# A change to a kernel

A Trainium2 kernel in raw Bass. Each change is traced through the code before it is run; then its result is given, and at the end why.

## The inputs

From the reference program:

~~~python
kernel_name = 'mk_seq_postln_d1_jaxref_r8_812c93'
~~~

The reference program's inputs, by name, type and shape:

~~~text
L0_attn_hidden_states: float32 [4, 256, 256]
L0_attn_W_in: float32 [10304, 256]
L0_attn_conv_w: float32 [6144, 4]
L0_attn_conv_b: float32 [6144]
L0_attn_dt_bias: float32 [64]
L0_attn_A_log: float32 [64]
L0_attn_D: float32 [64]
L0_attn_norm_weight: float32 [4096]
L0_attn_W_out: float32 [256, 4096]
L0_ffn_sim_matrix: float32 [256, 32]
L0_ffn_gates: float32 [32]
L0_ffn_w_q: float32 [32, 64, 256]
L0_ffn_w_k: float32 [32, 64, 256]
L0_ffn_w_v: float32 [32, 64, 256]
L0_ffn_o_weights: float32 [32, 64, 256]
~~~

## The kernel

This version passes the check below. Parts that the changes do not touch are left out, as marked.

~~~python
from contextlib import ExitStack
import concourse.bass as bass
from concourse import mybir
F32 = mybir.dt.float32
F32R = mybir.dt.float32r
BF16 = mybir.dt.bfloat16
ALU = mybir.AluOpType
ACT = mybir.ActivationFunctionType
AX_X = mybir.AxisListType.X
P = 128
BATCH, SEQ, DM = 4, 256, 256
TOK = BATCH * SEQ
NTT = TOK // P
KT = DM // P
HEADS, HD, NSTATE, GROUPS = 64, 64, 128, 8
HG = HEADS // GROUPS
PAIRS = HG // 2
GCH = HG * HD
XT = GCH // P
CONV_T = XT + 2
NT = CONV_T + XT
TAPS = 4
BLK = 3 * P
NPART = 3
HALF = TOK // 2
EPS = 1e-5
EXPERTS, EH = 32, 64
QUART = 4
EHQ = EH // QUART
TOPK = EXPERTS // 2
NEG = -3.4028234663852886e38
CONV_U = 2 * CONV_T
GATE_U = 2 * XT
UNITS = CONV_U + GATE_U
QS = BATCH * PAIRS
BESIDE = [
    [("x0", 1), ("u", 0)], [("x1", 1), ("u", 1)], [("s", 1)], [("u", 2)],
    [("x0", 2), ("u", 3)], [("x1", 2), ("u", 4)], [("s", 2)], [("u", 5)],
    [("x0", 3), ("u", 6)], [("x1", 3), ("u", 7)], [("s", 3)], [("u", 8), ("q", 0)],
    [("oa", 0), ("ob", 0)], [("u", 9), ("q", 1)], [("oa", 1), ("ob", 1)], [("q", 2)],
]
Y_BUF = [0, 1, 2, 0]
SPLIT_T = 5
SHIFTS = 4
BIG = 1e30
MISC = ([("x0", 0), ("x1", 0), ("s", 0)]
        + [use for step in BESIDE for use in step if use[0] not in ("u", "ob")] + [("oa", 2), ("q", 3), ("oa", 3)])
MISCS = len(MISC)
MISC_AT = {use: i for i, use in enumerate(MISC)}
DT_STEPS, CS_STEPS, SIM_STEPS = 5, 21, 23
V_SEQ, V_NORM, V_EXP, V_ROUTE = 2, 3, 20, 24
CS_FROM = 3
CONSTS = 11
def kernel_body(nc, xT, x_rows, w_in, w_dt, conv_wb, dt_bias, a_log, d_norm,
                          w_out, sim, gates, w_v, w_o, out):
    with ExitStack() as ctx:
        def sb(name, shape, dt=F32):
            return ctx.enter_context(nc.sbuf_tensor(name, shape, dt))
        def sem(name):
            return ctx.enter_context(nc.semaphore(name))
        cs_l_dram = nc.dram_tensor("cs_l_dram", (BATCH, NPART, HEADS, BLK), BF16, kind="Internal").ap()
        cs_s_dram = nc.dram_tensor("cs_s_dram", (BATCH, NPART, HEADS, SEQ), BF16, kind="Internal").ap()
        x_hi = sb("x_hi", [P, KT, TOK], F32R)
        x_lo = sb("x_lo", [P, KT, TOK], F32R)
        w_raw = sb("w_raw", [P, 4096])
        w_hi = sb("w_hi", [P, NT, KT, P], F32R)
        w_lo = sb("w_lo", [P, NT, KT, P], F32R)
        conv = [sb(f"conv{k}", [P, CONV_T * TOK]) for k in range(2)]
        gate = sb("gate", [P, XT * TOK])
        xdt = [sb(f"xdt{k}", [P, 2, GCH]) for k in range(2)]
        cs_l = [sb(f"cs_l{k}", [2 * NPART, HG, BLK], BF16) for k in range(2)]
        cs_s = [sb(f"cs_s{k}", [2 * NPART, HG, SEQ], BF16) for k in range(2)]
        mix_all = sb("mix_all", [P, 2, 2 * BLK])
        mix = [mix_all[:, k, :].rearrange("p (i c) -> p i c", i=2) for k in range(2)]
        score = [sb(f"score{k}", [P, BLK]) for k in range(2)]
        y_all = sb("y_all", [P, 3, XT * SEQ])
        y = [y_all[:, k, :].rearrange("p (j t) -> p j t", j=XT) for k in range(3)]
        shifted = [sb(f"shifted{k}", [P, HALF]) for k in range(SHIFTS)]
        squares = sb("squares", [P, XT, SEQ])
        sq_half = sb("sq_half", [P, 2, SEQ])
        sq_sum = [sb(f"sq_sum{k}", [P, SEQ]) for k in range(2)]
        wo_raw = sb("wo_raw", [P, XT, DM])
        wo_nw = sb("wo_nw", [P, XT, DM])
        acc = sb("acc", [P, NTT, DM])
        dt_tok = sb("dt_tok", [P, NTT, HEADS])
        ident = sb("ident", [P, P])
        ident_b = sb("ident_b", [P, P], BF16)
        above = sb("above", [P, P], BF16)
        ones = sb("ones", [P, P])
        taps_of = [sb(f"taps{k}", [P, CONV_T, TAPS + 1]) for k in range(2)]
        dnw = [sb(f"dnw{k}", [P, 2, XT]) for k in range(2)]
        dtb = sb("dtb", [HEADS, 1])
        alog = sb("alog", [HEADS, 1])
        neg_a = sb("neg_a", [HEADS, 1])
        wdt = sb("wdt", [P, KT, HEADS])
        var = [sb(f"var{k}", [P, 2]) for k in range(2)]
        rstd = [sb(f"rstd{k}", [P, 2]) for k in range(2)]
        mhalf = sb("mhalf", [P, 64])
        bns = sb("bns", [P, NTT, 6])
        bna = sb("bna", [P, NTT, 2])
        lnr = sb("lnr", [P, NTT])
        lnv = sb("lnv", [P, NTT])
        shift = sb("shift", [P, NTT // 2])
        simw = sb("simw", [P, KT, EXPERTS])
        simsq = sb("simsq", [P, KT, EXPERTS])
        sig = sb("sig", [BATCH, EXPERTS])
        small = sb("small", [BATCH, 24, EXPERTS])
        top = sb("top", [BATCH, 2, 8])
        seqT = sb("seqT", [P, KT, BATCH])
        seqsq = sb("seqsq", [P, KT, BATCH])
        quarter = sb("quarter", [P, QUART])
        route = sb("route", [P, 2, QUART, BATCH])
        def head_rows(t, k, w=TOK):
            return t[0:HEADS, k * TOK:k * TOK + w]
# ... lines 115 to 118 left out
        part_l = y_all[0:HEADS, :, :].rearrange("h k c -> h (k c)")[:, 0:BATCH * NPART * BLK // 2] \
            .bitcast(BF16).rearrange("h (b k l) -> h b k l", b=BATCH, k=NPART)
        neg_s = mix_all[0:HEADS, :, :].rearrange("h k c -> h (k c)")[:, 0:BATCH * NPART * SEQ // 2] \
            .bitcast(BF16).rearrange("h (b k l) -> h b k l", b=BATCH, k=NPART)
        x_raw = conv[0][:, (CONV_T - KT) * TOK:CONV_T * TOK].rearrange("p (k t) -> p k t", k=KT)
        wv_sb = conv[0][:, 0:4096].rearrange("p (h c) -> p h c", h=EHQ)
        wo_sb = w_raw[:, :].rearrange("p (h c) -> p h c", h=EHQ)
        x1T = conv[0][:, XT * TOK:(XT + KT) * TOK].rearrange("p (k t) -> p k t", k=KT)
        NB = EHQ * QUART * BATCH
        wvT = conv[1][:, 2048:2048 + KT * NB].rearrange("p (k h b) -> p k h b", k=KT, b=BATCH)
        woT = conv[1][:, 2560:2560 + KT * NB].rearrange("p (k h b) -> p k h b", k=KT, b=BATCH)
        wo_b = conv[1][0:EH, 3072:3072 + BATCH * DM].rearrange("h (b d) -> h b d", b=BATCH)
        comb = conv[1][0:EH, 4096:4096 + TOK].rearrange("h (b t) -> h b t", b=BATCH)
        x2 = gate[:, 0:NTT * DM].rearrange("p (t d) -> p t d", t=NTT)
        def bank(name):
            return ctx.enter_context(nc.psum_tensor(name, [P, 512], F32))
        proj = ctx.enter_context(nc.psum_tensor("proj", [P, 2, 512], F32))
        lmat = ctx.enter_context(nc.psum_tensor("lmat", [P, 2, 512], F32))
        yps = [bank("yps0"), bank("yps1")]
        misc = [bank("misc0"), bank("misc1")]
        x_loaded = sem("x_loaded")
        small_loaded = sem("small_loaded")
        w_loaded = sem("w_loaded")
        wo_loaded = sem("wo_loaded")
# ... lines 143 to 154 left out
        w_lo_done = sem("w_lo_done")
# ... lines 156 to 159 left out
        proj_ready = sem("proj_ready")
# ... lines 161 to 165 left out
        misc_ready = sem("misc_ready")
# ... lines 167 to 172 left out
        gated = sem("gated")
        sq_done = sem("sq_done")
        sqsum_done = sem("sqsum_done")
        var_done = sem("var_done")
        rstd_done = sem("rstd_done")
        wo_scaled = sem("wo_scaled")
        acc_done = sem("acc_done")
        tail_pe = sem("tail_pe")
        tail_v = sem("tail_v")
        tail_a = sem("tail_a")
        tail_p = sem("tail_p")
        wo_turned = sem("wo_turned")
        tap_step = sem("tap_step")
# ... lines 186 to 194 left out
        normed = sem("normed")
        def misc_no(g, kind, b):
            return g * MISCS + MISC_AT[(kind, b)]
        def misc_bank(kind, b):
            return misc[MISC_AT[(kind, b)] % 2]
        def unit_bank(n, u):
            if u < CONV_U and isinstance(n, int) and n == 0:
                return lmat[:, u % 2, :] if u % 4 >= 2 else proj[:, u % 2, :]
            return lmat[:, u - 2 * SPLIT_T, :] if 2 * SPLIT_T <= u < CONV_U else proj[:, u % 2, :]
        def pair_banks(q, last):
            return proj if last and q % 2 == 1 else lmat
        def x1_bank(b):
            return (proj if b < 2 else lmat)[:, b % 2, :]
        def conv_tile(k, j):
            return conv[k][:, j * TOK:(j + 1) * TOK]
        block = ctx.enter_context(nc.Block())
        @block.sync
        def _(sp):
# ... lines 213 to 217 left out
            sp.dma_start(sig[:, :], gates).then_inc(small_loaded, 16)
            sp.dma_start(w_raw[:, 0:NT * KT * P], w_in[0]).then_inc(w_loaded, 16)
            for k in range(2):
                sp.dma_start(taps_of[k][:, :, :], conv_wb[k]).then_inc(taps_loaded[k], 16)
            sp.dma_start(dnw[0][:, :, :], d_norm[0]).then_inc(dnw_loaded[0], 16)
            sp.dma_start(wo_raw[:, :, :], w_out[0]).then_inc(wo_loaded, 16)
            sp.dma_start(acc[:, :, :], x_rows).then_inc(acc_loaded, 16)
            sp.wait_ge(v_step, CS_STEPS)
            sp.dma_start(cs_l_dram.rearrange("b k h l -> h b k l"), part_l).then_inc(cs_stored, 16)
            sp.dma_start(cs_s_dram.rearrange("b k h l -> h b k l"), neg_s).then_inc(cs_stored, 16)
            sp.wait_ge(cs_stored, 2 * 16)
            sp.wait_ge(rows_set, 4)
            def load_cs(g, b):
                h = slice(HG * g, HG * g + HG) if isinstance(g, int) else bass.ds(HG * g, HG)
                sp.dma_start(cs_l[b % 2][0:NPART, :, :], cs_l_dram[b, :, h, :]).then_inc(cs_loaded[b % 2], 16)
                sp.dma_start(cs_s[b % 2][NPART:2 * NPART, :, :], cs_s_dram[b, :, h, :]) \
                    .then_inc(cs_loaded[b % 2], 16)
            load_cs(0, 0)
            sp.wait_ge(w_lo_done, 2)
            sp.dma_start(w_raw[:, 0:NT * KT * P], w_in[1]).then_inc(w_loaded, 16)
            load_cs(0, 1)
            def step(g, k, weights, next_group):
                def turn_cs(b):
                    if b < 2 or next_group:
                        sp.wait_ge(l_ready, QS * g + PAIRS * (b + 1))
                        if b < 2:
                            load_cs(g, b + 2)
                        else:
                            load_cs(g + 1, b - 2)
                turn_cs(0)
                if weights:
                    sp.wait_ge(conv_done, CONV_U * (g + 1))
                    sp.dma_start(taps_of[k][:, :, :], conv_wb[g + 2]).then_inc(taps_loaded[k], 16)
                    sp.wait_ge(w_lo_done, 2 * g + 4)
                    sp.dma_start(w_raw[:, 0:NT * KT * P], w_in[g + 2]).then_inc(w_loaded, 16)
                if next_group:
                    sp.wait_ge(gated, 1 + BATCH * g)
                    sp.dma_start(dnw[1 - k][:, :, :], d_norm[g + 1]).then_inc(dnw_loaded[1 - k], 16)
                    sp.wait_ge(wo_scaled, g + 1)
                    sp.dma_start(wo_raw[:, :, :], w_out[g + 1]).then_inc(wo_loaded, 16)
                for b in range(1, BATCH):
                    turn_cs(b)
            with sp.Fori(0, (GROUPS - 2) // 2) as i:
                step(2 * i, 0, True, True)
                step(2 * i + 1, 1, True, True)
            step(GROUPS - 2, 0, False, True)
            sp.wait_ge(gated, 1 + BATCH * (GROUPS - 1))
            for q in range(QUART):
                sp.dma_start(wv_sb[32 * q:32 * q + 32], w_v[:, EHQ * q:EHQ * (q + 1), :]).then_inc(experts_loaded, 16)
            sp.wait_ge(w_lo_done, 2 * GROUPS)
            for q in range(QUART):
                sp.dma_start(wo_sb[32 * q:32 * q + 32], w_o[:, EHQ * q:EHQ * (q + 1), :]).then_inc(experts_loaded, 16)
            step(GROUPS - 1, 1, False, False)
            out_rows = out.rearrange("b s d -> (b s) d").rearrange("(t p) d -> p t d", p=P)
            for t in range(NTT):
                if t < NTT // 2:
                    sp.wait_ge(normed_a, t + 1)
                else:
                    sp.wait_ge(normed, t - NTT // 2 + 1)
                sp.dma_start(out_rows[:, t, :], x2[:, t, :]).then_inc(out_stored, 16)
            sp.wait_ge(out_stored, 16 * NTT)
        @block.tensor
        def _(pe):
            def unit(n, u):
# ... lines 282 to 284 left out
                if u == 0:
                    pe.wait_ge(w_lo_done, 2 * n + 1)
                    if first:
                        pe.wait_ge(x_lo_done, KT)
                if u == 2 * SPLIT_T:
                    pe.wait_ge(w_lo_done, 2 * n + 2)
                if u < CONV_U and first:
                    if u >= 4:
# ... lines 293 to 309 left out
            def misc_wait(g, kind, b):
                pe.wait_ge(misc_free, misc_no(g, kind, b) + 1)
# ... lines 312 to 367 left out
            def sum_squares(g, b, signals=1):
                misc_wait(g, "q", b)
                pe.wait_ge(sqsum_done, BATCH * g + b + 1)
                for t in range(2):
                    mm = pe.matmul(misc_bank("q", b)[:, t:t + 1], lhsT=sq_sum[b % 2][:, t * P:(t + 1) * P],
                                   rhs=ones[:, 0:1], start=True, stop=True)
                mm.then_inc(misc_ready, signals)
            def project_out(g, b, t, signals=1):
                if t == 0:
                    misc_wait(g, "oa", b)
                    if b == 0:
                        pe.wait_ge(wo_scaled, g + 1)
                for j in range(XT):
                    mm = pe.matmul(misc_bank("oa", b)[:, t * DM:(t + 1) * DM],
                                   lhsT=y[Y_BUF[b]][:, j, t * P:(t + 1) * P], rhs=wo_nw[:, j, :],
                                   start=(j == 0), stop=(j == XT - 1))
                if t == 1 and signals:
                    mm.then_inc(misc_ready, signals)
            def turn_x1(b):
                pe.wait_ge(x1_normed, 2 * (b + 1))
                for t in range(2):
                    for k in range(KT):
                        mm = pe.transpose(x1_bank(b)[:, k * SEQ + t * P:k * SEQ + (t + 1) * P],
                                          acc[:, 2 * b + t, k * P:(k + 1) * P], ident[:, :])
                mm.then_inc(x1_turned, 1)
# ... lines 393 to 398 left out
            def step(g, k, project):
                for q in range(QS):
                    if q >= 1:
                        if project:
                            differences(g, q)
                        elif q + 1 < QS:
                            differences(g, q + 1, True)
                        mixed(g, q - 1)
                    elif not project:
                        differences(g, 1, True)
                    for what, i in BESIDE[q]:
                        if what == "u":
                            if project:
                                unit(g + 1, i)
                        elif what in ("x0", "x1"):
                            turn(g, k, i, int(what[1]))
                        elif what == "s":
                            scores(g, k, i)
                        elif what == "q":
                            sum_squares(g, i)
                        else:
                            project_out(g, i, ("oa", "ob").index(what))
                def units(first, count):
                    if project:
                        for u in range(first, first + count):
                            unit(g + 1, u)
                mixed(g, QS - 1)
                if not project:
                    project_out(g, BATCH - 2, 0)
                    project_out(g, BATCH - 2, 1)
                    turn_x1(0)
                    turn_x1(1)
                    pe.wait_ge(gated, 1 + BATCH * (g + 1))
                    project_out(g, BATCH - 1, 0)
                    project_out(g, BATCH - 1, 1, 0)
                    turn_x1(2)
                    sum_squares(g, BATCH - 1, 2)
                    turn_x1(3)
                    return
                units(2 * SPLIT_T, 1)
                project_out(g, BATCH - 2, 0)
                units(2 * SPLIT_T + 1, 1)
                project_out(g, BATCH - 2, 1)
                units(CONV_U, 3)
                sum_squares(g, BATCH - 1)
                units(CONV_U + 3, 1)
                project_out(g, BATCH - 1, 0)
                units(CONV_U + 4, 1)
                project_out(g, BATCH - 1, 1)
                units(CONV_U + 5, 2)
                if project:
                    open_group(g + 1, 1 - k)
# ... lines 451 to 526 left out
        def _(act):
            def split_hi(n, part):
                lo, hi = (0, SPLIT_T) if part == 0 else (SPLIT_T, NT)
                act.wait_ge(w_loaded, 16 * n + 16)
                if not (isinstance(n, int) and n == 0):
                    act.wait_ge(proj_ready, UNITS * n - (UNITS - 2 * SPLIT_T if part == 0 else 0))
                act.activation(w_hi[:, lo:hi, :, :].rearrange("p t k c -> p (t k c)"),
                               w_raw[:, lo * KT * P:hi * KT * P], ACT.Copy).then_inc(w_hi_done, 1)
            def first_tap(n, k, u, loads):
                j, half = u // 2, u % 2
                if u == 0 and not (isinstance(n, int) and n < 1):
                    act.wait_ge(gated, 1 + BATCH * (n - 1))
                if u == 0:
                    act.wait_ge(taps_loaded[k], 16 * (loads + 1))
                act.wait_ge(proj_ready, UNITS * n + u + 1)
                act.activation(conv_tile(k, j)[:, half * HALF:(half + 1) * HALF], unit_bank(n, u), ACT.Identity,
                               bias=taps_of[k][:, j, TAPS:TAPS + 1],
                               scale=taps_of[k][:, j, TAPS - 1:TAPS])
            def oldest_tap(n, k, u):
                if not (isinstance(n, int) and n == 0 and u < SHIFTS):
                    act.wait_ge(conv_done, CONV_U * n + u - SHIFTS + 1)
                j = u // 2
                src = unit_bank(n, u).rearrange("p (b t) -> p b t", t=SEQ)[:, :, 0:SEQ - TAPS + 1]
                dst = shifted[u % SHIFTS][:, :].rearrange("p (b t) -> p b t", t=SEQ)[:, :, TAPS - 1:SEQ]
                act.activation(dst, src, ACT.Identity, scale=taps_of[k][:, j, 0:1]).then_inc(old_tap, 1)
            def silu(n, k, i):
                act.wait_ge(conv_done, CONV_U * n + 2 * (i + 1))
                v = conv_tile(k, i)
                act.activation(v, v, ACT.Silu).then_inc(silu_done, 1)
            def gate_unit(n, u):
                half, j = u // XT, u % XT
                if j == 0:
                    if not (isinstance(n, int) and n == 0):
                        act.wait_ge(gated, 1 + BATCH * (n - 1) + 2 * half + 2)
                act.wait_ge(proj_ready, UNITS * n + CONV_U + u + 1)
                act.activation(gate[:, j * TOK + half * HALF:j * TOK + (half + 1) * HALF],
                               proj[:, u % 2, :], ACT.Silu).then_inc(gate_done, 1)
            def silus_and_gates(n, k):
                for u in range(GATE_U):
                    gate_unit(n, u)
                    if u < CONV_T:
                        silu(n, k, u)
            def square(g, b):
                act.wait_ge(gated, 1 + BATCH * g + b + 1)
                act.activation(squares[:, :, :], y[Y_BUF[b]][:, :, :], ACT.Square).then_inc(sq_done, 1)
            def step(turn, k, project, split):
                g = 2 * turn + k
                def units_of(q):
                    return [u for what, u in BESIDE[q] if what == "u" and project]
                def first_taps(q):
                    for u in units_of(q):
                        first_tap(g + 1, 1 - k, u, turn + k)
                def oldest_taps(q):
                    for u in units_of(q):
                        oldest_tap(g + 1, 1 - k, u)
                for q in range(QS):
                    b, p = q // PAIRS, q % PAIRS
                    if q >= 1:
                        first_taps(q - 1)
                    act.wait_ge(l_ready, QS * g + q + 1)
                    pair = pair_banks(q, not project)[:, :, 0:BLK]
                    act.activation(pair, pair, ACT.Exp, scale=-1.0).then_inc(exp_done, 1)
                    if q >= 1:
                        oldest_taps(q - 1)
                    if p == 2 and b >= 1:
                        square(g, b - 1)
                    if q == 3 and project:
                        split_hi(g + 1, 1)
                    if q == 15 and split:
                        split_hi(g + 2, 0)
                first_taps(QS - 1)
                oldest_taps(QS - 1)
                if project:
                    for u in range(2 * SPLIT_T, CONV_U):
                        first_tap(g + 1, 1 - k, u, turn + k)
                        oldest_tap(g + 1, 1 - k, u)
                        if u == 2 * SPLIT_T:
                            square(g, BATCH - 1)
                    silus_and_gates(g + 1, 1 - k)
                else:
                    square(g, BATCH - 1)
            act.wait_ge(x_loaded, 16)
            for k in range(KT):
                act.activation(x_hi[:, k, :], x_raw[:, k, :], ACT.Copy).then_inc(x_hi_done, 1)
            split_hi(0, 0)
            split_hi(0, 1)
            act.wait_ge(dt_ps, 2)
            act.wait_ge(small_loaded, 16 * 5)
# ... lines 615 to 622 left out
            act.activation(sp_abs, sp_abs, ACT.Ln, bias=1.0).then_inc(a_step, 1)
            act.activation(simsq[:, :, :], simw[:, :, :], ACT.Square).then_inc(a_step, 1)
            act.activation(sig[:, :], sig[:, :], ACT.Sigmoid).then_inc(a_step, 1)
            for u in range(CONV_U):
                first_tap(0, 0, u, 0)
                oldest_tap(0, 0, u)
            silus_and_gates(0, 0)
            split_hi(1, 0)
            with act.Fori(0, (GROUPS - 2) // 2) as i:
                step(i, 0, True, True)
                step(i, 1, True, True)
            step(GROUPS // 2 - 1, 0, True, False)
            step(GROUPS // 2 - 1, 1, False, False)
            for b in range(BATCH):
                act.wait_ge(x1_turned, b + 1)
                act.activation(x1T[:, :, b * SEQ:(b + 1) * SEQ], x1_bank(b).rearrange("p (k t) -> p k t", k=KT),
                               ACT.Copy).then_inc(x1_copied, 1)
            act.wait_ge(tail_v, V_EXP)
            act.activation(small[:, 9, :], small[:, 8, :], ACT.Exp).then_inc(a_step, 1)
# ... lines 642 to 644 left out
            for b in range(BATCH):
                act.wait_ge(tail_pe, 5 + b)
                act.activation(comb[:, b, :], proj[0:EH, b % 2, 0:SEQ], ACT.Copy).then_inc(tail_a, 1)
            act.wait_ge(final_shift, 1)
            for t in range(NTT // 2):
# ... lines 650 to 652 left out
        def _(dve):
# ... lines 654 to 658 left out
            def taps(n, k, u):
                j, half = u // 2, u % 2
                dve.wait_ge(old_tap, CONV_U * n + u + 1)
                src = unit_bank(n, u).rearrange("p (b t) -> p b t", t=SEQ)
                dst = conv_tile(k, j)[:, half * HALF:(half + 1) * HALF].rearrange("p (b t) -> p b t", t=SEQ)
                for s in range(1, TAPS - 1):
                    ins = dve.scalar_tensor_tensor(
                        out=dst[:, :, s:SEQ], in0=src[:, :, 0:SEQ - s], scalar=taps_of[k][:, j, TAPS - 1 - s:TAPS - s],
                        in1=dst[:, :, s:SEQ], op0=ALU.mult, op1=ALU.add)
                    if s < TAPS - 2:
                        ins.then_inc(tap_step, 1)
                        dve.wait_ge(tap_step, (TAPS - 3) * (CONV_U * n + u) + s)
                    else:
                        ins.then_inc(mid_taps, 1)
# ... lines 673 to 679 left out
            def take_score(g, b):
                dve.wait_ge(misc_ready, misc_no(g, "s", b) + 1)
                dve.tensor_copy(score[b % 2][:, :], misc_bank("s", b)[:, 0:BLK]).then_inc(misc_free, 1)
# ... lines 683 to 690 left out
            def take_y(g, k, q):
                b, p = q // PAIRS, q % PAIRS
                dve.wait_ge(y_ready, QS * g + q + 1)
                ins = dve.scalar_tensor_tensor(
                    out=y[Y_BUF[b]][:, p, :], in0=conv_tile(k, p)[:, b * SEQ:(b + 1) * SEQ], scalar=dnw[k][:, 0, p:p + 1],
                    in1=yps[q % 2][:, 0:SEQ], op0=ALU.mult, op1=ALU.add)
                ins.then_inc(y_free, 1)
            def take_var(g, b):
                dve.wait_ge(misc_ready, misc_no(g, "q", b) + 1)
                dve.tensor_scalar(var[b % 2][:, :], misc_bank("q", b)[:, 0:2], 1.0 / GCH, EPS,
                                  ALU.mult, ALU.add).then_inc(misc_free, 1)
            def take_out(g, b):
                dve.wait_ge(misc_ready, misc_no(g, "oa", b) + 1)
                dve.wait_ge(rstd_done, BATCH * g + b + 1)
                dve.wait_ge(acc_done, BATCH * g + b + 1)
                for t in range(2):
                    a = acc[:, 2 * b + t, :]
                    ins = dve.scalar_tensor_tensor(out=a, in0=misc_bank("oa", b)[:, t * DM:(t + 1) * DM],
                                                   scalar=rstd[b % 2][:, t:t + 1], in1=a,
                                                   op0=ALU.mult, op1=ALU.add)
                    ins.then_inc(acc_done if t == 0 else misc_free, 1)
            def x1_stats(b):
                g = GROUPS - 1
                dve.wait_ge(acc_done, BATCH * (g + 1) + b + 1)
                dve.wait_ge(misc_free, misc_no(g, "oa", b) + 3)
                for t in range(2 * b, 2 * b + 2):
                    dve.bn_stats(bns[:, t, :], acc[:, t, :]).then_inc(bn_step, 1)
                dve.wait_ge(bn_step, 4 * b + 2)
                for t in range(2 * b, 2 * b + 2):
                    dve.bn_aggr(bna[:, t, :], bns[:, t, :]).then_inc(bn_step, 1)
                dve.wait_ge(bn_step, 4 * b + 4)
                dve.tensor_scalar(lnv[:, 2 * b:2 * b + 2], bna[:, 2 * b:2 * b + 2, 1], EPS, None,
                                  ALU.add).then_inc(x1_var, 1)
            def x1_norm(b):
                dve.wait_ge(tail_p, 2 + b)
                for t in range(2 * b, 2 * b + 2):
                    dve.tensor_scalar(acc[:, t, :], acc[:, t, :], bna[:, t, 0:1], lnr[:, t:t + 1],
                                      ALU.subtract, ALU.mult).then_inc(x1_normed, 1)
            def x1_sum(b):
                dve.wait_ge(x1_copied, b + 1)
                dve.tensor_reduce(seqT[:, :, b], x1T[:, :, b * SEQ:(b + 1) * SEQ], AX_X, ALU.add) \
                    .then_inc(x1_summed, 1)
            def step(turn, k, project):
                g = 2 * turn + k
                dve.wait_ge(dnw_loaded[k], 16 * (turn + 1))
                def all_taps(q):
                    for what, u in BESIDE[q]:
                        if what == "u" and project:
                            taps(g + 1, 1 - k, u)
                def take(q):
                    for what, b in BESIDE[q]:
                        if what in ("x0", "x1"):
                            take_x(g, b, int(what[1]))
                        elif what == "s":
                            take_score(g, b)
                        elif what == "q":
                            take_var(g, b)
                        elif what == "ob":
                            take_out(g, b)
                for q in range(QS):
                    mixing(g, q, not project)
                    if q >= 1:
                        if ("ob", 0) in BESIDE[q - 1]:
                            take(q - 1)
                            take_y(g, k, q - 1)
                        else:
                            take_y(g, k, q - 1)
                            take(q - 1)
                        all_taps(q - 1)
                    if q == 14 and not project:
                        x1_stats(0)
                take_y(g, k, QS - 1)
                all_taps(QS - 1)
                take(QS - 1)
                if not project:
                    x1_stats(1)
                    x1_norm(0)
                    take_out(g, 2)
                    x1_norm(1)
                    x1_stats(2)
                    x1_sum(0)
                    x1_sum(1)
                    x1_norm(2)
                    take_var(g, 3)
                    take_out(g, 3)
                    x1_stats(3)
                    x1_norm(3)
                    x1_sum(2)
                    x1_sum(3)
                    return
                if project:
                    for u in range(2 * SPLIT_T, CONV_U):
                        taps(g + 1, 1 - k, u)
                take_out(g, BATCH - 2)
                take_var(g, BATCH - 1)
                take_out(g, BATCH - 1)
                if project:
                    open_group(g + 1)
            def open_group(g):
                take_x(g, 0, 0)
                take_x(g, 0, 1)
                take_score(g, 0)
            dve.memset(var[0][:, :], 0.0).then_inc(misc_free, 2)
            dve.memset(bns[:, :, :], 0.0).then_inc(acc_done, BATCH)
            dve.memset(mhalf[:, :], -0.5).then_inc(mix_done, 1)
            dve.memset(top[:, :, :], 0.0).then_inc(y_free, 2)
            chain(dve.memset(carry[:, :], 1.0))
# ... lines 798 to 822 left out
            def counted(ins):
                steps[0] += 1
                ins.then_inc(v_step, 1)
# ... lines 826 to 868 left out
            tv = [0]
            def tail(ins, wait=True):
                tv[0] += 1
                ins.then_inc(tail_v, 1)
                if wait:
                    dve.wait_ge(tail_v, tv[0])
# ... lines 875 to 877 left out
            assert tv[0] == V_SEQ
            dve.wait_ge(tail_pe, 1)
            dve.wait_ge(a_step, 7)
            tail(dve.tensor_copy(small[:, 0:2, :].rearrange("b a e -> b (a e)")[:, 0:33], yps[1][0:BATCH, 0:33]))
            assert tv[0] == V_NORM
            dve.wait_ge(tail_p, 2 + BATCH)
            tail(dve.scalar_tensor_tensor(out=small[:, 3, :], in0=small[:, 0, :], scalar=small[:, 23, 0:1],
                                          in1=small[:, 22, :], op0=ALU.mult, op1=ALU.mult))
            tail(dve.tensor_tensor(small[:, 3, :], small[:, 3, :], sig[:, :], ALU.subtract))
            tail(dve.tensor_scalar(small[:, 4, :], small[:, 3, :], 0.0, None, ALU.is_gt))
            tail(dve.tensor_reduce(small[:, 21, 0:1], small[:, 4, :], AX_X, ALU.max))
            tail(dve.tensor_scalar(small[:, 21, 1:2], small[:, 21, 0:1], -1.0, 1.0, ALU.mult, ALU.add))
            for r in range(TOPK // 8):
# ... lines 891 to 940 left out
            for t in range(NTT // 2, NTT):
                dve.tensor_scalar(x2[:, t, :], x2[:, t, :], bna[:, t, 0:1], lnr[:, t:t + 1],
                                  ALU.subtract, ALU.mult).then_inc(normed, 1)
        @block.gpsimd
        def _(pool):
            def split_lo(n, part):
                lo, hi = (0, SPLIT_T) if part == 0 else (SPLIT_T, NT)
                pool.wait_ge(w_hi_done, 2 * n + 1 + part)
                pool.tensor_tensor(w_lo[:, lo:hi, :, :].rearrange("p t k c -> p (t k c)"),
                                   w_raw[:, lo * KT * P:hi * KT * P],
                                   w_hi[:, lo:hi, :, :].rearrange("p t k c -> p (t k c)").bitcast(F32),
                                   ALU.subtract).then_inc(w_lo_done, 1)
            def scale_out_weights(g, k, loads):
                pool.wait_ge(dnw_loaded[k], 16 * (loads + 1))
                pool.wait_ge(wo_loaded, 16 * g + 16)
                pool.tensor_tensor(wo_nw[:, :, :], wo_raw[:, :, :],
                                   dnw[k][:, 1, :].unsqueeze(2).to_broadcast([P, XT, DM]),
                                   ALU.mult).then_inc(wo_scaled, 1)
            def add_oldest(n, k, u):
                j, half = u // 2, u % 2
                pool.wait_ge(mid_taps, CONV_U * n + u + 1)
                dst = conv_tile(k, j)[:, half * HALF:(half + 1) * HALF] \
                    .rearrange("p (b t) -> p b t", t=SEQ)[:, :, TAPS - 1:SEQ]
                src = shifted[u % SHIFTS][:, :].rearrange("p (b t) -> p b t", t=SEQ)[:, :, TAPS - 1:SEQ]
                pool.tensor_tensor(dst, dst, src, ALU.add).then_inc(conv_done, 1)
            def gate_y(g, b):
                pool.wait_ge(y_free, QS * g + PAIRS * (b + 1) + 2)
                if b % 2 == 0:
                    pool.wait_ge(gate_done, GATE_U * g + XT * (b // 2 + 1))
                gv = gate[:, :].rearrange("p (j t) -> p j t", j=XT)[:, :, b * SEQ:(b + 1) * SEQ]
                pool.tensor_tensor(y[Y_BUF[b]][:, :, :], y[Y_BUF[b]][:, :, :], gv, ALU.mult).then_inc(gated, 1)
            def sum_tiles(g, b):
                pool.wait_ge(sq_done, BATCH * g + b + 1)
                pool.tensor_tensor(sq_half[:, :, :], squares[:, 0:2, :], squares[:, 2:4, :], ALU.add) \
                    .then_inc(pool_step, 1)
                pool.wait_ge(pool_step, BATCH * g + b + 1)
                pool.tensor_tensor(sq_sum[b % 2][:, :], sq_half[:, 0, :], sq_half[:, 1, :], ALU.add).then_inc(sqsum_done, 1)
            def root(g, b):
                pool.wait_ge(misc_free, misc_no(g, "q", b) + 3)
                pool.tensor_tensor(rstd[b % 2][:, :], var[b % 2][:, :], mhalf[:, 0:2], ALU.pow) \
                    .then_inc(rstd_done, 1)
            def x1_root(b):
                pool.wait_ge(x1_var, b + 1)
                pool.tensor_tensor(lnr[:, 2 * b:2 * b + 2], lnv[:, 2 * b:2 * b + 2], mhalf[:, 0:2], ALU.pow) \
                    .then_inc(tail_p, 1)
            def step(turn, k, split, next_group):
                g = 2 * turn + k
                split_rest = not (k == 1 and not next_group)
                def add_units(units):
                    if split_rest:
                        for u in units:
                            add_oldest(g + 1, 1 - k, u)
                for q in range(1, QS):
                    b = q // PAIRS - 1
                    if q == 3 and split_rest:
                        split_lo(g + 1, 1)
                    if q % PAIRS == 0:
                        gate_y(g, b)
                    if q == 12:
                        root(g, 0)
                    if q == 14:
                        root(g, 1)
                    if q >= PAIRS and q % PAIRS == 2:
                        sum_tiles(g, b)
                    add_units([u for what, u in BESIDE[q - 1] if what == "u"])
                gate_y(g, BATCH - 1)
                root(g, BATCH - 2)
                if not split_rest:
                    x1_root(0)
                sum_tiles(g, BATCH - 1)
                if not split_rest:
                    x1_root(1)
                    x1_root(2)
                add_units(range(2 * SPLIT_T, CONV_U))
                if split:
                    split_lo(g + 2, 0)
                root(g, BATCH - 1)
                if next_group:
                    pool.wait_ge(misc_ready, misc_no(g, "oa", BATCH - 1) + 1)
                    scale_out_weights(g + 1, 1 - k, turn + k)
            pool.memset(ident[:, :], 0.0).then_inc(consts, 1)
            pool.memset(above[:, :], BIG).then_inc(consts, 1)
            pool.memset(ones[:, :], 1.0).then_inc(consts, 1)
            pool.memset(quarter[:, :], 0.0).then_inc(consts, 1)
            pool.memset(small[:, :, :], 0.0).then_inc(consts, 1)
# ... lines 1026 to 1036 left out
            pool.tensor_tensor(x_lo[:, 1, :], x_raw[:, 1, :], x_hi[:, 1, :].bitcast(F32), ALU.subtract) \
                .then_inc(x_lo_done, 1)
            pool.wait_ge(w_lo_done, 1)
            split_lo(0, 1)
            scale_out_weights(0, 0, 0)
            pool.memset(cs_l[1][:, :, :], 1.0).then_inc(rows_set, 1)
            pool.memset(sq_half[:, :, :], 0.0).then_inc(gated, 1)
            for u in range(CONV_U):
                add_oldest(0, 0, u)
# ... lines 1046 to 1050 left out
                step(i, 0, True, True)
                step(i, 1, True, True)
            step(GROUPS // 2 - 1, 0, False, True)
            step(GROUPS // 2 - 1, 1, False, False)
            x1_root(BATCH - 1)
            pool.wait_ge(tail_v, V_NORM)
            pool.tensor_tensor(small[:, 23, 0:1], small[:, 1, 0:1], mhalf[0:BATCH, 0:1], ALU.pow) \
                .then_inc(tail_p, 1)
            for half in range(2):
                pool.wait_ge(x2_done, half + 1)
                tiles = slice(half * NTT // 2, (half + 1) * NTT // 2)
                pool.tensor_tensor(lnr[:, tiles], lnv[:, tiles], mhalf[:, 0:NTT // 2], ALU.pow).then_inc(tail_p, 1)
def kernel(L0_attn_hidden_states, L0_attn_W_in, L0_attn_conv_w, L0_attn_conv_b, L0_attn_dt_bias, L0_attn_A_log,
           L0_attn_D, L0_attn_norm_weight, L0_attn_W_out, L0_ffn_sim_matrix, L0_ffn_gates, L0_ffn_w_q, L0_ffn_w_k,
# ... lines 1065 to 1072 left out
    def by_group(a, tiles):
        return a.reshape(GROUPS, tiles, P, *a.shape[1:])
# ... lines 1075 to 1080 left out
    arrays = {
# ... lines 1082 to 1091 left out
        "gates": np.tile(np.asarray(L0_ffn_gates).reshape(1, EXPERTS), (BATCH, 1)),
# ... lines 1093 to 1097 left out
    for name, a in arrays.items():
        arrays[name] = a = np.ascontiguousarray(a)
        args.append(nc.dram_tensor(name, a.shape, mybir.dt.from_np(a.dtype), kind="ExternalInput").ap())
    out = nc.dram_tensor("out", (BATCH, SEQ, DM), F32, kind="ExternalOutput").ap()
# ... lines 1102 to 1105 left out
~~~

## The check

Each version is built for the chip and then run in the instruction-level simulator with its race detector on. The run must end, and the outputs must be finite and agree with the reference within bounds. A version can fail by a data race, a semaphore race, a deadlock, NaN or inf, wrong values, a read of memory that it has not written, or a refusal by the build. The simulator fills memory that was never written with NaN and refuses most reads of bytes that still belong to an earlier tile. The race detector takes semaphore waits and drains, with what follows from them, as order. Queue order serves between TensorE's matmuls and transposes, except in the row-tile case below; on another engine it does not order a compute instruction's write after an earlier compute instruction's read, whatever the distance. It also counts as data races, when nothing orders them, two engines on one PSUM bank and 32-partition quadrant, reads included; two matmuls from different row tiles of one tiling mode into one bank and quadrant; and two Pool instructions in which different Q7 cores both read or both write the same 16 partitions, the cores being counted from each operand's start partition. A wait on an engine's compute instruction covers its earlier compute instructions. Most reads of SBUF or PSUM bytes last written under another tensor's name are refused, padding included.

## Change 1, to the kernel above

~~~diff
--- before.py
+++ after.py
@@ -39,6 +39,7 @@
     [("x0", 3), ("u", 6)], [("x1", 3), ("u", 7)], [("s", 3)], [("u", 8), ("q", 0)],
     [("oa", 0), ("ob", 0)], [("u", 9), ("q", 1)], [("oa", 1), ("ob", 1)], [("q", 2)],
 ]
+HIGH_AT = [7, 13, 15]
 Y_BUF = [0, 1, 2, 0]
 SPLIT_T = 5
 SHIFTS = 4
@@ -62,9 +63,10 @@
         cs_s_dram = nc.dram_tensor("cs_s_dram", (BATCH, NPART, HEADS, SEQ), BF16, kind="Internal").ap()
         x_hi = sb("x_hi", [P, KT, TOK], F32R)
         x_lo = sb("x_lo", [P, KT, TOK], F32R)
-        w_raw = sb("w_raw", [P, 4096])
-        w_hi = sb("w_hi", [P, NT, KT, P], F32R)
-        w_lo = sb("w_lo", [P, NT, KT, P], F32R)
+        w_raw = sb("w_raw", [P, NT * KT * P])
+        w_parts = sb("w_parts", [P, 2 * NT * KT * P], F32R)
+        w_hi, w_lo = (w_parts[:, k * NT * KT * P:(k + 1) * NT * KT * P]
+                      .rearrange("p (t k c) -> p t k c", t=NT, k=KT) for k in range(2))
         conv = [sb(f"conv{k}", [P, CONV_T * TOK]) for k in range(2)]
         gate = sb("gate", [P, XT * TOK])
         xdt = [sb(f"xdt{k}", [P, 2, GCH]) for k in range(2)]
@@ -75,12 +77,15 @@
         score = [sb(f"score{k}", [P, BLK]) for k in range(2)]
         y_all = sb("y_all", [P, 3, XT * SEQ])
         y = [y_all[:, k, :].rearrange("p (j t) -> p j t", j=XT) for k in range(3)]
+        y_lo = [y_all[:, k, :].bitcast(F32R).rearrange("p (j t) -> p j t", j=XT) for k in range(3)]
         shifted = [sb(f"shifted{k}", [P, HALF]) for k in range(SHIFTS)]
         squares = sb("squares", [P, XT, SEQ])
         sq_half = sb("sq_half", [P, 2, SEQ])
         sq_sum = [sb(f"sq_sum{k}", [P, SEQ]) for k in range(2)]
         wo_raw = sb("wo_raw", [P, XT, DM])
-        wo_nw = sb("wo_nw", [P, XT, DM])
+        wo_hi = sb("wo_hi", [P, XT, DM], F32R)
+        wo_lo = sb("wo_lo", [P, XT, DM], F32R)
+        y_hi = sb("y_hi", [P, XT, SEQ], F32R)
         acc = sb("acc", [P, NTT, DM])
         dt_tok = sb("dt_tok", [P, NTT, HEADS])
         ident = sb("ident", [P, P])
@@ -122,7 +127,7 @@
             .bitcast(BF16).rearrange("h (b k l) -> h b k l", b=BATCH, k=NPART)
         x_raw = conv[0][:, (CONV_T - KT) * TOK:CONV_T * TOK].rearrange("p (k t) -> p k t", k=KT)
         wv_sb = conv[0][:, 0:4096].rearrange("p (h c) -> p h c", h=EHQ)
-        wo_sb = w_raw[:, :].rearrange("p (h c) -> p h c", h=EHQ)
+        wo_sb = w_parts[:, 0:EHQ * DM].bitcast(F32).rearrange("p (h c) -> p h c", h=EHQ)
         x1T = conv[0][:, XT * TOK:(XT + KT) * TOK].rearrange("p (k t) -> p k t", k=KT)
         NB = EHQ * QUART * BATCH
         wvT = conv[1][:, 2048:2048 + KT * NB].rearrange("p (k h b) -> p k h b", k=KT, b=BATCH)
@@ -176,6 +181,10 @@
         var_done = sem("var_done")
         rstd_done = sem("rstd_done")
         wo_scaled = sem("wo_scaled")
+        wo_hi_done = sem("wo_hi_done")
+        wo_lo_done = sem("wo_lo_done")
+        y_hi_done = sem("y_hi_done")
+        y_lo_done = sem("y_lo_done")
         acc_done = sem("acc_done")
         tail_pe = sem("tail_pe")
         tail_v = sem("tail_v")
@@ -222,6 +231,8 @@
             sp.dma_start(dnw[0][:, :, :], d_norm[0]).then_inc(dnw_loaded[0], 16)
             sp.dma_start(wo_raw[:, :, :], w_out[0]).then_inc(wo_loaded, 16)
             sp.dma_start(acc[:, :, :], x_rows).then_inc(acc_loaded, 16)
+            sp.wait_ge(w_lo_done, 2)
+            sp.dma_start(w_raw[:, 0:NT * KT * P], w_in[1]).then_inc(w_loaded, 16)
             sp.wait_ge(v_step, CS_STEPS)
             sp.dma_start(cs_l_dram.rearrange("b k h l -> h b k l"), part_l).then_inc(cs_stored, 16)
             sp.dma_start(cs_s_dram.rearrange("b k h l -> h b k l"), neg_s).then_inc(cs_stored, 16)
@@ -233,8 +244,6 @@
                 sp.dma_start(cs_s[b % 2][NPART:2 * NPART, :, :], cs_s_dram[b, :, h, :]) \
                     .then_inc(cs_loaded[b % 2], 16)
             load_cs(0, 0)
-            sp.wait_ge(w_lo_done, 2)
-            sp.dma_start(w_raw[:, 0:NT * KT * P], w_in[1]).then_inc(w_loaded, 16)
             load_cs(0, 1)
             def step(g, k, weights, next_group):
                 def turn_cs(b):
@@ -253,7 +262,7 @@
                 if next_group:
                     sp.wait_ge(gated, 1 + BATCH * g)
                     sp.dma_start(dnw[1 - k][:, :, :], d_norm[g + 1]).then_inc(dnw_loaded[1 - k], 16)
-                    sp.wait_ge(wo_scaled, g + 1)
+                    sp.wait_ge(wo_lo_done, g + 1)
                     sp.dma_start(wo_raw[:, :, :], w_out[g + 1]).then_inc(wo_loaded, 16)
                 for b in range(1, BATCH):
                     turn_cs(b)
@@ -264,7 +273,7 @@
             sp.wait_ge(gated, 1 + BATCH * (GROUPS - 1))
             for q in range(QUART):
                 sp.dma_start(wv_sb[32 * q:32 * q + 32], w_v[:, EHQ * q:EHQ * (q + 1), :]).then_inc(experts_loaded, 16)
-            sp.wait_ge(w_lo_done, 2 * GROUPS)
+            sp.wait_ge(proj_ready, UNITS * GROUPS)
             for q in range(QUART):
                 sp.dma_start(wo_sb[32 * q:32 * q + 32], w_o[:, EHQ * q:EHQ * (q + 1), :]).then_inc(experts_loaded, 16)
             step(GROUPS - 1, 1, False, False)
@@ -374,13 +383,16 @@
                 mm.then_inc(misc_ready, signals)
             def project_out(g, b, t, signals=1):
                 if t == 0:
+                    pe.wait_ge(y_lo_done, BATCH * g + b + 1)
                     misc_wait(g, "oa", b)
                     if b == 0:
-                        pe.wait_ge(wo_scaled, g + 1)
-                for j in range(XT):
+                        pe.wait_ge(wo_lo_done, g + 1)
+                parts = [(a, w, j) for j in range(XT)
+                         for a, w in ((y_hi, wo_hi), (y_hi, wo_lo), (y_lo[Y_BUF[b]], wo_hi))]
+                for i, (a, w, j) in enumerate(parts):
                     mm = pe.matmul(misc_bank("oa", b)[:, t * DM:(t + 1) * DM],
-                                   lhsT=y[Y_BUF[b]][:, j, t * P:(t + 1) * P], rhs=wo_nw[:, j, :],
-                                   start=(j == 0), stop=(j == XT - 1))
+                                   lhsT=a[:, j, t * P:(t + 1) * P], rhs=w[:, j, :],
+                                   start=(i == 0), stop=(i == len(parts) - 1))
                 if t == 1 and signals:
                     mm.then_inc(misc_ready, signals)
             def turn_x1(b):
@@ -428,16 +440,14 @@
                     project_out(g, BATCH - 2, 1)
                     turn_x1(0)
                     turn_x1(1)
-                    pe.wait_ge(gated, 1 + BATCH * (g + 1))
                     project_out(g, BATCH - 1, 0)
                     project_out(g, BATCH - 1, 1, 0)
                     turn_x1(2)
                     sum_squares(g, BATCH - 1, 2)
                     turn_x1(3)
                     return
-                units(2 * SPLIT_T, 1)
+                units(2 * SPLIT_T, 2)
                 project_out(g, BATCH - 2, 0)
-                units(2 * SPLIT_T + 1, 1)
                 project_out(g, BATCH - 2, 1)
                 units(CONV_U, 3)
                 sum_squares(g, BATCH - 1)
@@ -561,14 +571,21 @@
                 act.wait_ge(proj_ready, UNITS * n + CONV_U + u + 1)
                 act.activation(gate[:, j * TOK + half * HALF:j * TOK + (half + 1) * HALF],
                                proj[:, u % 2, :], ACT.Silu).then_inc(gate_done, 1)
-            def silus_and_gates(n, k):
+            def silus_and_gates(n, k, g):
                 for u in range(GATE_U):
                     gate_unit(n, u)
                     if u < CONV_T:
                         silu(n, k, u)
+                    if u == 1 and g is not None:
+                        y_high(g, BATCH - 1)
             def square(g, b):
                 act.wait_ge(gated, 1 + BATCH * g + b + 1)
                 act.activation(squares[:, :, :], y[Y_BUF[b]][:, :, :], ACT.Square).then_inc(sq_done, 1)
+            def y_high(g, b):
+                act.wait_ge(gated, 1 + BATCH * g + b + 1)
+                if b >= 1:
+                    act.wait_ge(misc_ready, misc_no(g, "oa", b - 1) + 1)
+                act.activation(y_hi[:, :, :], y[Y_BUF[b]][:, :, :], ACT.Copy).then_inc(y_hi_done, 1)
             def step(turn, k, project, split):
                 g = 2 * turn + k
                 def units_of(q):
@@ -590,6 +607,12 @@
                         oldest_taps(q - 1)
                     if p == 2 and b >= 1:
                         square(g, b - 1)
+                    if q == 1:
+                        act.wait_ge(wo_scaled, g + 1)
+                        act.wait_ge(misc_ready, misc_no(g, "x0", 0) + 1)
+                        act.activation(wo_hi[:, :, :], wo_raw[:, :, :], ACT.Copy).then_inc(wo_hi_done, 1)
+                    if q in HIGH_AT:
+                        y_high(g, HIGH_AT.index(q))
                     if q == 3 and project:
                         split_hi(g + 1, 1)
                     if q == 15 and split:
@@ -602,9 +625,10 @@
                         oldest_tap(g + 1, 1 - k, u)
                         if u == 2 * SPLIT_T:
                             square(g, BATCH - 1)
-                    silus_and_gates(g + 1, 1 - k)
+                    silus_and_gates(g + 1, 1 - k, g)
                 else:
                     square(g, BATCH - 1)
+                    y_high(g, BATCH - 1)
             act.wait_ge(x_loaded, 16)
             for k in range(KT):
                 act.activation(x_hi[:, k, :], x_raw[:, k, :], ACT.Copy).then_inc(x_hi_done, 1)
@@ -626,7 +650,7 @@
             for u in range(CONV_U):
                 first_tap(0, 0, u, 0)
                 oldest_tap(0, 0, u)
-            silus_and_gates(0, 0)
+            silus_and_gates(0, 0, None)
             split_hi(1, 0)
             with act.Fori(0, (GROUPS - 2) // 2) as i:
                 step(i, 0, True, True)
@@ -709,6 +733,11 @@
                                                    scalar=rstd[b % 2][:, t:t + 1], in1=a,
                                                    op0=ALU.mult, op1=ALU.add)
                     ins.then_inc(acc_done if t == 0 else misc_free, 1)
+            def y_low(g, b):
+                dve.wait_ge(y_hi_done, BATCH * g + b + 1)
+                dve.wait_ge(sq_done, BATCH * g + b + 1)
+                dve.tensor_tensor(y_lo[Y_BUF[b]], y[Y_BUF[b]], y_hi[:, :, :].bitcast(F32),
+                                  ALU.subtract).then_inc(y_lo_done, 1)
             def x1_stats(b):
                 g = GROUPS - 1
                 dve.wait_ge(acc_done, BATCH * (g + 1) + b + 1)
@@ -757,9 +786,14 @@
                             take_y(g, k, q - 1)
                             take(q - 1)
                         all_taps(q - 1)
+                    if q == 10:
+                        y_low(g, 0)
+                    if q == 13:
+                        y_low(g, 1)
                     if q == 14 and not project:
                         x1_stats(0)
                 take_y(g, k, QS - 1)
+                y_low(g, 2)
                 all_taps(QS - 1)
                 take(QS - 1)
                 if not project:
@@ -771,6 +805,7 @@
                     x1_sum(0)
                     x1_sum(1)
                     x1_norm(2)
+                    y_low(g, 3)
                     take_var(g, 3)
                     take_out(g, 3)
                     x1_stats(3)
@@ -782,6 +817,7 @@
                     for u in range(2 * SPLIT_T, CONV_U):
                         taps(g + 1, 1 - k, u)
                 take_out(g, BATCH - 2)
+                y_low(g, BATCH - 1)
                 take_var(g, BATCH - 1)
                 take_out(g, BATCH - 1)
                 if project:
@@ -953,7 +989,7 @@
             def scale_out_weights(g, k, loads):
                 pool.wait_ge(dnw_loaded[k], 16 * (loads + 1))
                 pool.wait_ge(wo_loaded, 16 * g + 16)
-                pool.tensor_tensor(wo_nw[:, :, :], wo_raw[:, :, :],
+                pool.tensor_tensor(wo_raw[:, :, :], wo_raw[:, :, :],
                                    dnw[k][:, 1, :].unsqueeze(2).to_broadcast([P, XT, DM]),
                                    ALU.mult).then_inc(wo_scaled, 1)
             def add_oldest(n, k, u):
@@ -992,6 +1028,10 @@
                             add_oldest(g + 1, 1 - k, u)
                 for q in range(1, QS):
                     b = q // PAIRS - 1
+                    if q == 2:
+                        pool.wait_ge(wo_hi_done, g + 1)
+                        pool.tensor_tensor(wo_lo[:, :, :], wo_raw[:, :, :], wo_hi[:, :, :].bitcast(F32),
+                                           ALU.subtract).then_inc(wo_lo_done, 1)
                     if q == 3 and split_rest:
                         split_lo(g + 1, 1)
                     if q % PAIRS == 0:
@@ -1016,7 +1056,6 @@
                     split_lo(g + 2, 0)
                 root(g, BATCH - 1)
                 if next_group:
-                    pool.wait_ge(misc_ready, misc_no(g, "oa", BATCH - 1) + 1)
                     scale_out_weights(g + 1, 1 - k, turn + k)
             pool.memset(ident[:, :], 0.0).then_inc(consts, 1)
             pool.memset(above[:, :], BIG).then_inc(consts, 1)
~~~

### Trace

1. The diff, in order.
 - `HIGH_AT` is new.
 - `w_raw` shrinks from 4096 to 2560 columns. `w_hi`/`w_lo` become halves of `w_parts` (5120 F32R columns).
 - `y_lo` is an F32R view of `y_all`. `wo_nw` gives way to `wo_hi`, `wo_lo`; `y_hi` is added.
 - `wo_sb` moves to `w_parts[:, 0:4096]`.
 - Four semaphores are added.
 - SP loads `w_in[1]` earlier, waits `wo_lo_done` before `wo_raw`, and waits `proj_ready` before `wo_sb`.
 - PE `project_out` runs 12 matmuls per t and waits `y_lo_done`, `wo_lo_done`; one `gated` wait goes; unit 11 moves ahead.
 - ACT gains `y_high` and the `wo_hi` copy; DVE gains `y_low`.
 - Pool scales `wo_raw` in place, writes `wo_lo`, and loses a `misc_ready` wait.

2. Space, in bytes per partition.
 - Before: x parts 16384, w_raw 16384, w parts 20480, conv 49152, gate 16384, xdt 8192, cs 20480, mix 6144, score 3072, y_all 12288, shifted 8192, squares and sums 8192, wo 8192, acc 8192, dt_tok 2048. That is 203776.
 - Small tensors: ident, ident_b, above, ones 1536; taps 240; dnw 64; three 4-byte columns 12; wdt 512; var/rstd 32; mhalf 256; bns/bna 256; lnr/lnv/shift 80; simw/simsq 512; sig 128; small 3072; top 64; seqT/seqsq 64; quarter 16; route 128. That is 6972, so 210748 in all.
 - The change adds 4096 (`wo_lo`) and 4096 (`y_hi`) and takes away 6144 (`w_raw`): 212796. The Trainium skill's SBUF page gives about 208 KiB usable, 212992 bytes, so 196 remain.
 - Rounding each small tensor up to 32 bytes would add 228 and overrun by 32. The allocator's rounding is not printed, and lines 115 to 118 are left out. It fits as counted; this stays a residual risk.

3. Are the new operands legal? ACT Copy into F32R is the form `split_hi` uses. `y_low` has shape [128, 4, 256] throughout, with `y_hi[:, :, :].bitcast(F32)`, and output elements coincide exactly with in0. Both inputs start at partition 0. The matmul pairs are all F32R, 128 stationary and 256 moving columns, output 256 fp32 in one bank. Each t opens with `start=(i == 0)` and closes before the next t opens. Clearing bits leaves the data of t=0, as the PSUM page states. Legal.

4. Weights of the out projection, group g.
 - Pool writes `wo_raw` in place, then `wo_scaled` = g+1. ACT at q=1 waits that, and `misc_ready` 20g+1. The item before it, oa 3 of g-1, is number 20g-1, so PE has finished reading the old `wo_hi` and `wo_lo`.
 - Pool at q=2 waits `wo_hi_done` g+1 and writes `wo_lo`; the same chain orders PE's older reads. PE at b=0 waits `wo_lo_done` g+1, covering both.
 - SP refills `wo_raw` after `wo_lo_done` g+1, which follows ACT's and Pool's reads.
 - The removed Pool `misc_ready` wait protected `wo_nw` against PE. PE never reads `wo_raw`, so nothing remains for it to protect.

5. Does `y_low` overwrite y before its readers? It waits `y_hi_done` 4g+b+1 and `sq_done` 4g+b+1, so both ACT reads are complete; those waited `gated`, so Pool's product is in place. Order of signals on ACT: squares at q=6, 10, 14, then the tail; highs at q=7, 13, 15, then the tail. Counts rise in b order.

6. Reuse of `y_hi`. `y_high` for b≥1 waits oa b-1, whose matmuls waited `y_lo_done`; thus DVE's read is ordered as well. For b=0 the ACT wait at q=1 on x0 covers oa 3 of the previous group. In the last group oa 3 gives no own signal, but no later `y_high` exists.

7. Reuse of y buffer 0 by b=3. `take_y` for q=12 runs at DVE q=13, after `take(12)` because `("ob", 0)` is in `BESIDE[12]`. `take_out(g, 0)` waits oa 0, so PE's reads of `y_lo[0]` are done. Buffers 1 and 2 return in the next group, after oa 1 and oa 2 were waited. Ordered.

8. A cycle in the middle? DVE q=13: `y_low(g, 1)` needs ACT q=13 `y_high`, which needs oa 0 from PE q=12; that needs `y_low(g, 0)` from DVE q=10. PE q=14 then uses `y_lo_done` 4g+2. `y_low(g, 2)` follows `take_y(15)`; its high at ACT q=15 needs oa 1 from PE q=14 and `gated` from Pool q=12. All point backward.

9. Group end with a next group.
 - PE: units 10, 11, oa 2, units 12 to 14, q 3, unit 15, oa 3.
 - ACT: taps 10 and 11 with `square` 3, gate units 0 and 1, then `y_high` 3, which needs oa 2 and PE unit 13; both precede q 3.
 - DVE: taps 10, 11, `take_out` 2, `y_low` 3, `take_var` 3. PE's oa 3 needs `y_low` 3 and oa 2 freed.
 - Moving unit 11 ahead of oa 2 makes nothing earlier wait on oa 2. `unit` and `open_group` are partly left out. No cycle in the printed lines.

10. Last group. DVE reaches `y_low(g, 3)` after `x1_sum(1)` and `x1_norm(2)`. `x1_sum` needs ACT copies, issued after `y_high` 3, which needs only oa 2 and `gated`. PE issues `turn_x1(0)` and `(1)` before `project_out(3)`, so the copies can finish. `y_lo_done` 32 then releases it; this also replaces the removed `gated` wait, through `y_high`. `take_var` 3 waits the double signal of `sum_squares`, which needs `x1_normed` 6, already given by `x1_norm(2)`.

11. `wo_sb` over `w_parts[:, 0:4096]` covers all of `w_hi` and 1536 columns of `w_lo`. For group 7's weights the readers are PE units and Pool's `split_lo`. `proj_ready` 160 equals 20 units × 8 groups; `gate_unit` itself waits 140+12+8 = 160. Every unit waited on `w_lo_done`, so Pool is behind it too. Group 7's cs parts 0 and 1 are already loaded in SP's step 6, so this SP wait closes no loop.

12. The earlier `w_in[1]` load waits `w_lo_done` 2, met by Pool after `w_hi_done`. ACT's two splits come before its `dt_ps` wait, and the printed chain does not need `cs_stored`. Pool lines 1026 to 1036 are left out. The next `w_loaded` count, 32, follows a finished first load.

13. Arithmetic: hi·hi + hi·lo + lo·hi drops only lo·lo, so values should stay near fp32, as the input projection's hi and lo parts do. The squares are taken from full y before it is overwritten.

14. The forecast is a pass. The riskiest new access is the in-place `y_lo` write, closed by `dve.wait_ge(sq_done, BATCH * g + b + 1)` with the `y_hi_done` wait. What remains is the tight space total of step 2, which would end in a refusal by the build.

Verdict before the run: it passes the check (chance of passing: 72 in 100).

### Result

The version was refused by the build.

~~~text
AssertionError: ran out of SBUF while allocating tensor seqsq (dt.float32[128, 2, 4]); need 32B, have 0B (base=229344, top=229344)
  line 1141, in kernel: kernel_body(nc, *args, out)
  line 115, in kernel_body: seqsq = sb("seqsq", [P, KT, BATCH])
  line 59, in sb: return ctx.enter_context(nc.sbuf_tensor(name, shape, dt))
~~~

## Trying a fix

Step 2 named this risk. The message's `need 32B` is `seqsq`; `base` and `top` meet at 229344, so 0B remain. With `quarter` rounded to 32 and `route` 128, at least 192 bytes are missing. `sq_half` can reuse `squares[:, 0:2, :]`, freeing 2048; its start-up memset moves to `rstd[0]`.

~~~diff
--- before.py
+++ after.py
@@ -81,5 +81,5 @@
         shifted = [sb(f"shifted{k}", [P, HALF]) for k in range(SHIFTS)]
         squares = sb("squares", [P, XT, SEQ])
-        sq_half = sb("sq_half", [P, 2, SEQ])
+        sq_half = squares[:, 0:2, :]
         sq_sum = [sb(f"sq_sum{k}", [P, SEQ]) for k in range(2)]
         wo_raw = sb("wo_raw", [P, XT, DM])
@@ -1080,5 +1080,5 @@
             scale_out_weights(0, 0, 0)
             pool.memset(cs_l[1][:, :, :], 1.0).then_inc(rows_set, 1)
-            pool.memset(sq_half[:, :, :], 0.0).then_inc(gated, 1)
+            pool.memset(rstd[0][:, :], 0.0).then_inc(gated, 1)
             for u in range(CONV_U):
                 add_oldest(0, 0, u)
~~~

The 2048 bytes cover the missing 192 and leave 1856. The first add in `sum_tiles` becomes exactly in place, and its `pool_step` wait orders the second. ACT's next `square` waits for a later `gated`, which covers both Pool adds. The first `root` waits on `misc_free`, behind `sqsum_done`, which covers the memset of `rstd[0]`. Risks are a left-out use of `sq_half` or `rstd`, and a fault in the change that the refusal hid. Chance of passing: 80 in 100.

The patched version was refused by the build.

~~~text
DOES NOT COMPILE: [INTERNAL_ERROR] [NCC_INLA001] Unhandled exception with message: === BIR verification failed ===
Reason: Instruction output is consumed by FP32r matmult I-335 but is not rounded to FP32r
Instruction: I-298
Opcode: DMACopy
Instruction Source: (DMACopy: I-298)Source Kernel "kernel:"File "kernel.py",line 278
Output index: 0
Argument AP:
Access Pattern: [[5120,32],[1,4096]]
Offset: 0
Memory Location: {w_parts}@SB<0,43136>(128x20480)#Internal DebugInfo: <w_parts||[128, 5120]>
~~~

### A second try, on top of the first

The space fault is gone; one that it hid shows. `I-298` is the `wo_sb` DMA, pattern [[5120,32],[1,4096]] of `w_parts`. It writes unrounded fp32 where FP32r matmul `I-335` reads, whatever the order in time. The change set this off by moving `wo_sb`. `y_lo` slips likewise: it views `y_all`, which `take_y` and `gate_y` write as F32, so it needs its own F32R tensor. `wo_sb` needs 4096 plain columns: `w_raw` takes in `shifted` as views, and SP waits for the last `conv_done`. Paying 4096 bytes for `y_lo`, `y_all` shrinks to the 2304 columns of `part_l`. Hence two y buffers, with `y_low` of b=0 and b=1 finished before `take_y` of q=8 and q=12; queue order does not cover that read, so `y_low` waits for itself.

~~~diff
--- before.py
+++ after.py
@@ -41,5 +41,5 @@
 ]
 HIGH_AT = [7, 13, 15]
-Y_BUF = [0, 1, 2, 0]
+Y_BUF = [0, 1, 0, 1]
 SPLIT_T = 5
 SHIFTS = 4
@@ -64,5 +64,5 @@
         x_hi = sb("x_hi", [P, KT, TOK], F32R)
         x_lo = sb("x_lo", [P, KT, TOK], F32R)
-        w_raw = sb("w_raw", [P, NT * KT * P])
+        w_raw = sb("w_raw", [P, NT * KT * P + SHIFTS * HALF])
         w_parts = sb("w_parts", [P, 2 * NT * KT * P], F32R)
         w_hi, w_lo = (w_parts[:, k * NT * KT * P:(k + 1) * NT * KT * P]
@@ -76,8 +76,9 @@
         mix = [mix_all[:, k, :].rearrange("p (i c) -> p i c", i=2) for k in range(2)]
         score = [sb(f"score{k}", [P, BLK]) for k in range(2)]
-        y_all = sb("y_all", [P, 3, XT * SEQ])
-        y = [y_all[:, k, :].rearrange("p (j t) -> p j t", j=XT) for k in range(3)]
-        y_lo = [y_all[:, k, :].bitcast(F32R).rearrange("p (j t) -> p j t", j=XT) for k in range(3)]
-        shifted = [sb(f"shifted{k}", [P, HALF]) for k in range(SHIFTS)]
+        y_all = sb("y_all", [P, 3, BATCH * BLK // 2])
+        y_flat = y_all[:, :, :].rearrange("p k c -> p (k c)")
+        y = [y_flat[:, k * XT * SEQ:(k + 1) * XT * SEQ].rearrange("p (j t) -> p j t", j=XT) for k in range(2)]
+        y_lo = sb("y_lo", [P, XT, SEQ], F32R)
+        shifted = [w_raw[:, NT * KT * P + k * HALF:NT * KT * P + (k + 1) * HALF] for k in range(SHIFTS)]
         squares = sb("squares", [P, XT, SEQ])
         sq_half = squares[:, 0:2, :]
@@ -128,5 +129,5 @@
         x_raw = conv[0][:, (CONV_T - KT) * TOK:CONV_T * TOK].rearrange("p (k t) -> p k t", k=KT)
         wv_sb = conv[0][:, 0:4096].rearrange("p (h c) -> p h c", h=EHQ)
-        wo_sb = w_parts[:, 0:EHQ * DM].bitcast(F32).rearrange("p (h c) -> p h c", h=EHQ)
+        wo_sb = w_raw[:, 0:EHQ * DM].rearrange("p (h c) -> p h c", h=EHQ)
         x1T = conv[0][:, XT * TOK:(XT + KT) * TOK].rearrange("p (k t) -> p k t", k=KT)
         NB = EHQ * QUART * BATCH
@@ -274,5 +275,6 @@
             for q in range(QUART):
                 sp.dma_start(wv_sb[32 * q:32 * q + 32], w_v[:, EHQ * q:EHQ * (q + 1), :]).then_inc(experts_loaded, 16)
-            sp.wait_ge(proj_ready, UNITS * GROUPS)
+            sp.wait_ge(w_lo_done, 2 * GROUPS)
+            sp.wait_ge(conv_done, CONV_U * GROUPS)
             for q in range(QUART):
                 sp.dma_start(wo_sb[32 * q:32 * q + 32], w_o[:, EHQ * q:EHQ * (q + 1), :]).then_inc(experts_loaded, 16)
@@ -389,5 +391,5 @@
                         pe.wait_ge(wo_lo_done, g + 1)
                 parts = [(a, w, j) for j in range(XT)
-                         for a, w in ((y_hi, wo_hi), (y_hi, wo_lo), (y_lo[Y_BUF[b]], wo_hi))]
+                         for a, w in ((y_hi, wo_hi), (y_hi, wo_lo), (y_lo, wo_hi))]
                 for i, (a, w, j) in enumerate(parts):
                     mm = pe.matmul(misc_bank("oa", b)[:, t * DM:(t + 1) * DM],
@@ -737,6 +739,7 @@
                 dve.wait_ge(y_hi_done, BATCH * g + b + 1)
                 dve.wait_ge(sq_done, BATCH * g + b + 1)
-                dve.tensor_tensor(y_lo[Y_BUF[b]], y[Y_BUF[b]], y_hi[:, :, :].bitcast(F32),
+                dve.tensor_tensor(y_lo[:, :, :], y[Y_BUF[b]][:, :, :], y_hi[:, :, :].bitcast(F32),
                                   ALU.subtract).then_inc(y_lo_done, 1)
+                dve.wait_ge(y_lo_done, BATCH * g + b + 1)
             def x1_stats(b):
                 g = GROUPS - 1
@@ -779,4 +782,6 @@
                 for q in range(QS):
                     mixing(g, q, not project)
+                    if q == 13:
+                        y_low(g, 1)
                     if q >= 1:
                         if ("ob", 0) in BESIDE[q - 1]:
@@ -787,8 +792,6 @@
                             take(q - 1)
                         all_taps(q - 1)
-                    if q == 10:
+                    if q == 8:
                         y_low(g, 0)
-                    if q == 13:
-                        y_low(g, 1)
                     if q == 14 and not project:
                         x1_stats(0)
~~~

No F32 writer should touch FP32r operands now. Space grows by 4096 and shrinks by 3072, leaving 832 of the 1856 bytes. Each `y_low` overwrites the single `y_lo` only after `y_high`, which waited for the previous oa. At DVE q=13 the needed high wants oa 0 of PE q=12, released by `y_low` at q=8, so no cycle shows. Left-out uses of `y_all` or `shifted`, and values or races not yet run, are the risk. Chance of passing: 66 in 100.

The patched version passed the check.

The pass confirms that the space suffices and that the build accepts the FP32r operands; the version was not run on a chip. The patch cures both faults and gives up the third y buffer. That the `y_lo` view would also have been refused is likely, not shown. The forecast's "which waited for the previous oa" fails for b=0, where ACT's x0 wait at q=1 serves. The added `w_lo_done` wait is implied by `conv_done`.

## Why change 1 failed

The allocator's limit is exact, and the first message gives its top, 229344; the page gives only an approximate total. That padding counts follows from both messages. In the second, `w_parts` starts at 43136, behind 26624 bytes of `x_hi`, `x_lo` and `w_raw`, so the first tensor starts at 16512 and 212832 bytes are left for tensors. In the refused version the tensors in front of `seqsq`, each rounded up to 32 bytes, come to exactly 212832; unrounded they come to 212620 and `seqsq` would have fitted. The kernel before the change had 1856 bytes spare on the same count, against a net growth of 2048.

The second rule comes from the build's verifier: as its message says, the output of an instruction such as this DMA, when an FP32r matmul consumes it, must be rounded to FP32r. The message points at a DMA of the tail. The matmul `I-335` is not printed; it is probably one of the input projection, which does not use that data. If so, the test goes by memory location rather than by lifetime. A `bitcast` changes the type of a view, not the rounding of writers that go through another view.

Before the change, `w_raw` held the expert weights and was an operand of no FP32r matmul. The out projection read `y` and `wo_nw` as plain F32, so their F32 writers were allowed.

On a chip. The build refuses this version, so no program exists and nothing reaches a chip.

The trace in hindsight. Step 2 went wrong first. Its raw sum recounts correctly, and it even found that rounding "would add 228 and overrun by 32". It then set this aside with "It fits as counted; this stays a residual risk", taking 212992 as an exact limit. The exact shortage could not be known beforehand, but several tensors of 4 to 16 bytes per partition made a margin of 196 doubtful.

Step 3 asked "Are the new operands legal?" and its answer "Legal" was false for the version as a whole: it looked at dtypes and shapes of the new instructions, not at the other writers of the same storage. Step 11 then checked `wo_sb` over `w_parts` for readers alone. A plain DMA into a tensor declared F32R was printed there.

Step 14 ranked the in-place `y_lo` write as the riskiest access for its ordering, though the build is met before any race. The first run says nothing about the ordering in steps 4 to 12. The patched version keeps much of that order but has two y buffers and a separate `y_lo`, so its pass does not test step 7 as written.

To carry over. When a change adds SBUF tensors and the byte total comes within a few hundred bytes of the limit, round small tensors up to 32 bytes and let an overrun decide the forecast; a small margin is doubtful even then, since here 160 bytes fewer than 208 KiB could be used. For storage that an FP32r matmul reads, list every writer, DMAs and writes through F32 views included: one that does not round to F32R can be refused by the build, as the `wo_sb` DMA was here.
